# A change to a kernel

A Trainium2 kernel in raw Bass. Each change is traced through the code before it is run; then its result is given, and at the end why.

## The inputs

From the reference program:

~~~python
kernel_name = 'mk_macaron_d2_jaxref_r8_0972d0'
~~~

The reference program's inputs, by name, type and shape:

~~~text
L0_attn_u: float32 [1, 2048, 512]
L0_attn_Lambda_ri: float32 [64, 2]
L0_attn_p_ri: float32 [64, 2]
L0_attn_q_ri: float32 [64, 2]
L0_attn_Vc_ri: float32 [64, 64, 2]
L0_attn_Ct_ri: float32 [1, 64, 2]
L0_attn_Bp: float32 [64, 1]
L0_attn_D: float32 [1]
L0_attn_log_step: float32 [1]
L0_ffn_qweight: int32 [512, 384]
L0_ffn_weight_scale: float32 [512, 1]
L0_ffn_weight_zero_point: float32 [512, 1]
L0_ffn_bias: float32 [512]
L1_attn_Lambda_ri: float32 [64, 2]
L1_attn_p_ri: float32 [64, 2]
L1_attn_q_ri: float32 [64, 2]
L1_attn_Vc_ri: float32 [64, 64, 2]
L1_attn_Ct_ri: float32 [1, 64, 2]
L1_attn_Bp: float32 [64, 1]
L1_attn_D: float32 [1]
L1_attn_log_step: float32 [1]
L1_ffn_W_gate: float32 [1376, 512]
L1_ffn_W_up: float32 [1376, 512]
L1_ffn_W_down: float32 [512, 1376]
~~~

## The kernel

This version passes the check below.

~~~python
from contextlib import ExitStack
import numpy as np
import concourse.bass as bass
from concourse import mybir
F32 = mybir.dt.float32
F32R = mybir.dt.float32r
I32 = mybir.dt.int32
ALU = mybir.AluOpType
ACT = mybir.ActivationFunctionType
AX = mybir.AxisListType
P = 128
ROWS = 2048
D = 512
F = 1376
NS = 64
EPS = 1e-5
TILES = ROWS // P
KT = D // P
FT = (F + P - 1) // P
BLK = 4
STATS_AHEAD, RSTD_AHEAD, NORM_AHEAD, XT_AHEAD = 7, 6, 5, 4
SLOTS = 4
GATE0, UP0, DOWN0 = 0, KT * F, 2 * KT * F
WCOLS = DOWN0 + FT * D
CHUNK = 520
NCHUNK = WCOLS // CHUNK
EARLY_CHUNKS = 28
assert NCHUNK * CHUNK == WCOLS
HALF = KT // 2
(LAM_R, LAM_I, P_R, P_I, Q_R, Q_I, CT_R, CT_I, LOGSTEP, D_0, D_1) = range(11)
VC0 = 12
BP0 = VC0 + 2 * NS
IDENT, CAUSAL, TWIST_C1, TWIST_S, TWIST_C2 = 0, P, 2 * P, 4 * P, 6 * P
NPLUS = 8 * P
FOLD = NPLUS + 2 * KT
TABCOLS = FOLD + HALF
PARCOLS = BP0 + NS
def chunks_up_to(col):
    return -(-col // CHUNK)
def fwidth(f):
    return min(P, F - f * P)
def build(nc, x_in, params, qweight, qshift, qrows, qbias, wffn, cos_in, sin_in, omega_in, table_in, out):
    with ExitStack() as ctx:
        cursor = [(nc.sbuf_base + 31) // 32 * 32]
        counter = [0]
        def sb(name, shape, dt):
            size = int(np.prod(shape[1:])) * 4
            t = nc.alloc_sbuf_tensor_at(name, shape, dt, offset=cursor[0])
            at = cursor[0]
            cursor[0] += (size + 31) // 32 * 32
            return t, at
        def overlay(name, shape, dt, at):
            return nc.alloc_sbuf_tensor_at(name, shape, dt, offset=at)
        def sem(name):
            return ctx.enter_context(nc.semaphore(name))
        Wh, wh_at = sb("ffn_w_hi", [P, WCOLS], F32R)
        Wl, wl_at = sb("ffn_w_lo", [P, WCOLS], F32R)
        X, _ = sb("x_rows", [P, TILES, D], F32)
        TOEh, _ = sb("toeplitz_hi", [P, 2, D], F32R)
        TOEl, _ = sb("toeplitz_lo", [P, 2, D], F32R)
        XTh, _ = sb("xt_hi", [P, KT, SLOTS, P], F32R)
        XTl, _ = sb("xt_lo", [P, KT, SLOTS, P], F32R)
        LN, _ = sb("normalised", [P, SLOTS, D], F32)
        Hh, h_at = sb("hidden_hi", [P, 2, D], F32R)
        Hl, _ = sb("hidden_lo", [P, 2, D], F32R)
        G, _ = sb("gated", [P, 2, CHUNK], F32)
        ident, _ = sb("identity", [P, P], F32)
        bnst, _ = sb("bn_stats", [P, SLOTS, 6], F32)
        mv, _ = sb("mean_var", [P, SLOTS, 2], F32)
        veps, _ = sb("var_eps", [P, SLOTS, 1], F32)
        rstd, _ = sb("rstd", [P, SLOTS, 1], F32)
        nmr, _ = sb("minus_mean_rstd", [P, SLOTS, 1], F32)
        mneg, _ = sb("minus_mean", [P, SLOTS, 1], F32)
        consts, _ = sb("constant_columns", [P, 5], F32)
        assert cursor[0] <= nc.sbuf_usable_end, (cursor[0], nc.sbuf_usable_end)
        tail = EARLY_CHUNKS * CHUNK * 4
        Qh = overlay("dequant_hi", [P, KT, D], F32R, h_at)
        Ql = overlay("dequant_lo", [P, KT, D], F32R, wl_at + tail)
        biasB = overlay("half_bias", [P, D], F32, wh_at + tail)
        sc = [wh_at]
        def scratch(name, shape, dt=F32):
            t = overlay(name, shape, dt, sc[0])
            sc[0] += (int(np.prod(shape[1:])) * 4 + 31) // 32 * 32
            return t
        par = scratch("s4_params", [P, PARCOLS])
        cosT = scratch("cos_table", [P, HALF, D])
        sinT = scratch("sin_table", [P, HALF, D])
        om = scratch("omega_terms", [P, 3, D])
        tab = scratch("small_tables", [P, TABCOLS])
        qraw = scratch("q_raw", [P, KT, D], I32)
        qsh = scratch("q_shift", [P, 1], I32)
        wq = scratch("dequant_f32", [P, KT, D])
        assert sc[0] <= wh_at + tail
        sc[0] = wl_at
        zsB = scratch("zero_point_and_scale_rows", [P, 2, D])
        den_r = scratch("den_r", [P, D])
        den_i = scratch("den_i", [P, D])
        mag = scratch("den_abs2", [P, D])
        tmp = scratch("den_tmp", [P, D])
        Rr = scratch("inv_den_r", [P, D])
        Ri = scratch("inv_den_i", [P, D])
        bprod = scratch("b_products", [P, 2, NS])
        vec = scratch("b_and_p", [P, 2, 2])
        part = scratch("numer_parts", [P, 4, 2])
        small = scratch("s4_small", [P, 16])
        num_r = scratch("numer_r", [P, 2, 2])
        num_i = scratch("numer_i", [P, 2, 2])
        rhs1 = scratch("cauchy_rhs_re", [P, 2, 8])
        rhs2 = scratch("cauchy_rhs_im", [P, 2, 8])
        kk = scratch("cauchy_sums", [P, KT, 2, 8])
        cm = scratch("complex_work", [P, 16, KT, 2])
        at_r = scratch("at_roots_r", [P, KT, 2])
        at_i = scratch("at_roots_i", [P, KT, 2])
        fold = scratch("folded_roots", [P, 6, HALF, 2])
        tw = scratch("twist_tmp", [P, 2, P])
        A1 = scratch("twisted_1", [P, 2, HALF, P])
        A2 = scratch("twisted_2", [P, 2, HALF, P])
        toe = scratch("toeplitz_f32", [P, 2, D])
        assert sc[0] <= wl_at + tail
        front = [ctx.enter_context(nc.psum_tensor(f"front{i}", [P, D], F32)) for i in range(4)]
        acc = [ctx.enter_context(nc.psum_tensor(f"acc{i}", [P, D], F32)) for i in range(BLK)]
        params_in = sem("params_in")
        omega_in_sem = sem("omega_in")
        quant_in = [sem("quant_in_0"), sem("quant_in_1")]
        rows_in = sem("zero_point_scale_in")
        bias_in = sem("bias_in")
        ident_in = sem("ident_in")
        tables_in = sem("tables_in")
        waves_in = sem("cos_sin_in")
        x_in_sem = [sem(f"x_in_{g}") for g in range(TILES // BLK)]
        chunk_in = [sem("chunk_in_even"), sem("chunk_in_odd")]
        chunk_hi = sem("chunk_hi")
        split_by_pool = sem("split_by_pool")
        split_by_dve = sem("split_by_dve")
        setup_dve = sem("setup_dve")
        setup_pool = sem("setup_pool")
        b_ready = sem("b_ready")
        numer_ready = sem("numer_ready")
        coef_ready = sem("coef_ready")
        den_scaled = sem("den_scaled")
        den_ready = sem("den_ready")
        den_squared = sem("den_squared")
        mag_ready = sem("mag_ready")
        den_recip = sem("den_recip")
        inv_den_ready = sem("inv_den_ready")
        cauchy_ready = sem("cauchy_ready")
        twisted_ready = sem("twisted_ready")
        toeplitz_sum = sem("toeplitz_sum")
        toe_ready = sem("toe_ready")
        toe_hi = sem("toe_hi")
        toe_split = sem("toe_split")
        dequant_ready = sem("dequant_ready")
        dequant_hi = sem("dequant_hi")
        dequant_split = sem("dequant_split")
        bias_ready = sem("bias_ready")
        scale_halved = sem("scale_halved")
        const_ready = sem("const_ready")
        stats_raw = sem("stats_raw")
        stats_ready = sem("stats_ready")
        eps_added = sem("eps_added")
        rstd_made = sem("rstd_made")
        mean_negated = sem("mean_negated")
        rstd_ready = sem("rstd_ready")
        norm_done = sem("norm_done")
        transposed = sem("transposed")
        xt_hi_done = sem("xt_hi_done")
        xt_ready = sem("xt_ready")
        bias_added = sem("bias_added")
        acc_ready = sem("acc_ready")
        x_updated = sem("x_updated")
        gate_ready = sem("gate_ready")
        up_ready = sem("up_ready")
        silu_done = sem("silu_done")
        prod_done = sem("prod_done")
        hid_hi_done = sem("hid_hi_done")
        hid_ready = sem("hid_ready")
        down_done = sem("down_done")
        stored = sem("stored")
        block = ctx.enter_context(nc.Block())
        x_v = x_in.rearrange("o (t p) d -> p (o t) d", p=P)
        out_v = out.rearrange("o (t p) d -> p (o t) d", p=P)
        LIGHT = {0: ("quant", 0), 1: ("conv", 0), 2: ("quant", 0), 4: ("conv", 1)}
        POOL_CHUNKS = TILES
        WEIGHT_VISITS = {1: ((0, TILES, 1, 0),),
                         2: ((0, TILES - SLOTS, 1, POOL_CHUNKS), (TILES - SLOTS, TILES, 0, 0))}
        NO_WEIGHTS = ((0, TILES, 0, 0),)
        BLOCKS_BEFORE = {3: 0, 5: TILES // BLK}
        BIAS_BEFORE = {0: 0, 2: TILES}
        def sum_bank(stage, s):
            return (s + 2) % BLK if stage < 3 else s
        def x_tile(t, ahead=0):
            if isinstance(t, int):
                at = (t + ahead) % TILES
                return X[:, at:at + 1, :].rearrange("p o d -> p (o d)")
            return X[:, bass.ds((t + ahead) % TILES if ahead else t, 1), :].rearrange("p o d -> p (o d)")
        def stats_step(dve, v0, t, s, ahead=0):
            slot = (s + ahead) % SLOTS
            v = v0 + t + ahead
            if v0 or v >= TILES:
                dve.wait_ge(x_updated, v - TILES + 1)
            elif t % BLK == 0 or ahead:
                dve.wait_ge(x_in_sem[v // BLK], 16)
            if v0 or v >= SLOTS:
                dve.wait_ge(norm_done, v - SLOTS + 1)
            nc.vector.bn_stats(bnst[:, slot, :], x_tile(t, ahead)).then_inc(stats_raw, 1)
        def stats_halves_written(dve, v0, t, ahead=0):
            dve.wait_ge(stats_raw, v0 + t + ahead + 1)
        def aggregate_step(s, ahead=0):
            slot = (s + ahead) % SLOTS
            nc.vector.bn_aggr(mv[:, slot, :], bnst[:, slot, :]).then_inc(stats_ready, 1)
        def rstd_step(pool, v0, t, s, ahead=0):
            slot = (s + ahead) % SLOTS
            v = v0 + t + ahead
            pool.wait_ge(stats_ready, v + 1)
            nc.gpsimd.tensor_tensor(mneg[:, slot, :], mv[:, slot, 0:1], consts[:, 2:3], ALU.mult).then_inc(mean_negated, 1)
            nc.gpsimd.tensor_tensor(veps[:, slot, :], mv[:, slot, 1:2], consts[:, 0:1], ALU.add).then_inc(eps_added, 1)
            pool.wait_ge(eps_added, v + 1)
            nc.gpsimd.tensor_tensor(rstd[:, slot, :], veps[:, slot, :], consts[:, 1:2], ALU.pow).then_inc(rstd_made, 1)
            pool.wait_ge(rstd_made, v + 1)
            pool.wait_ge(mean_negated, v + 1)
            nc.gpsimd.tensor_tensor(nmr[:, slot, :], mneg[:, slot, :], rstd[:, slot, :], ALU.mult).then_inc(rstd_ready, 1)
        def norm_step(act, v0, t, s, ahead=0):
            slot = (s + ahead) % SLOTS
            v = v0 + t + ahead
            if v0 or v >= SLOTS:
                act.wait_ge(transposed, v - SLOTS + 1)
            act.wait_ge(rstd_ready, v + 1)
            nc.scalar.activation(LN[:, slot, :], x_tile(t, ahead), ACT.Identity, bias=nmr[:, slot, :],
                                 scale=rstd[:, slot, :]).then_inc(norm_done, 1)
        def transpose_step(pe, v0, t, s, ahead=0):
            slot = (s + ahead) % SLOTS
            pe.wait_ge(norm_done, v0 + t + ahead + 1)
            for j in range(KT):
                last = nc.tensor.transpose(front[slot][:, j * P:(j + 1) * P],
                                           LN[:, slot, j * P:(j + 1) * P], ident[:])
            last.then_inc(transposed, 1)
        def bank(slot):
            return front[slot][:, :].rearrange("p (j r) -> p j r", j=KT)
        def xt_hi_step(act, v0, t, s, ahead=0):
            slot = (s + ahead) % SLOTS
            act.wait_ge(transposed, v0 + t + ahead + 1)
            nc.scalar.activation(XTh[:, :, slot, :], bank(slot), ACT.Copy).then_inc(xt_hi_done, 1)
        def xt_lo_step(dve, v0, t, s, ahead=0):
            slot = (s + ahead) % SLOTS
            dve.wait_ge(xt_hi_done, v0 + t + ahead + 1)
            nc.vector.tensor_tensor(XTl[:, :, slot, :], bank(slot), XTh[:, :, slot, :].bitcast(F32),
                                    ALU.subtract).then_inc(xt_ready, 1)
        def update_step(dve, v0, t, a, scale):
            dve.wait_ge(acc_ready, v0 + t + 1)
            xt = x_tile(t)
            if scale == 1.0:
                nc.vector.tensor_tensor(xt, acc[a][:], xt, ALU.add).then_inc(x_updated, 1)
            else:
                nc.vector.scalar_tensor_tensor(out=xt, in0=acc[a][:], scalar=scale, in1=xt,
                                               op0=ALU.mult, op1=ALU.add).then_inc(x_updated, 1)
        @block.sync
        def _(sp):
            sp.dma_start(par[:], params).then_inc(params_in, 16)
            sp.dma_start(X[:, 0:BLK, :], x_v[:, 0:BLK, :]).then_inc(x_in_sem[0], 16)
            sp.dma_start(ident[:], table_in[:, IDENT:IDENT + P]).then_inc(ident_in, 16)
            sp.dma_start(qsh[:], qshift).then_inc(rows_in, 16)
            sp.dma_start(zsB[:], qrows.partition_broadcast(P)).then_inc(rows_in, 16)
            for h in range(HALF):
                js = slice(2 * h, 2 * h + 2)
                sp.dma_start(qraw[:, js, :], qweight[:, js, :]).then_inc(quant_in[h], 16)
            sp.dma_start(om[:], omega_in.partition_broadcast(P)).then_inc(omega_in_sem, 16)
            sp.dma_start(X[:, BLK:2 * BLK, :], x_v[:, BLK:2 * BLK, :]).then_inc(x_in_sem[1], 16)
            sp.dma_start(biasB[:], qbias.partition_broadcast(P)).then_inc(bias_in, 16)
            sp.dma_start(tab[:], table_in).then_inc(tables_in, 16)
            sp.dma_start(X[:, 2 * BLK:3 * BLK, :], x_v[:, 2 * BLK:3 * BLK, :]).then_inc(x_in_sem[2], 16)
            sp.dma_start(cosT[:], cos_in).then_inc(waves_in, 16)
            sp.dma_start(sinT[:], sin_in).then_inc(waves_in, 16)
            sp.dma_start(X[:, 3 * BLK:4 * BLK, :], x_v[:, 3 * BLK:4 * BLK, :]).then_inc(x_in_sem[3], 16)
            def load_chunk(c, parity):
                cols = bass.ds(c * CHUNK, CHUNK)
                sp.dma_start(G[:, parity, :], wffn[:, cols]).then_inc(chunk_in[parity], 16)
            load_chunk(0, 0)
            load_chunk(1, 1)
            with sp.Fori(1, POOL_CHUNKS // 2 + 1) as pair:
                for parity in range(2):
                    sp.wait_ge(split_by_pool, pair * 2 + parity - 1)
                    load_chunk(pair * 2 + parity, parity)
            with sp.Fori(1, (NCHUNK - POOL_CHUNKS) // 2) as pair:
                for parity in range(2):
                    sp.wait_ge(split_by_dve, pair * 2 + parity - 1)
                    load_chunk(POOL_CHUNKS + pair * 2 + parity, parity)
            for b in range(TILES // BLK - 1):
                sp.wait_ge(x_updated, 5 * TILES + (b + 1) * BLK)
                sp.dma_start(out_v[:, b * BLK:(b + 1) * BLK, :], X[:, b * BLK:(b + 1) * BLK, :]).then_inc(stored, 16)
            for t in range(TILES - BLK, TILES):
                sp.wait_ge(x_updated, 5 * TILES + t + 1)
                sp.dma_start(out_v[:, t:t + 1, :], X[:, t:t + 1, :]).then_inc(stored, 16)
            sp.wait_ge(stored, 16 * (TILES // BLK - 1 + BLK))
        @block.gpsimd
        def _(pool):
            TT = nc.gpsimd.tensor_tensor
            values = (EPS, -0.5, -1.0, float(np.e), 2.0)
            for i, value in enumerate(values):
                nc.gpsimd.memset(consts[:, i:i + 1], value).then_inc(const_ready, 1)
            nc.gpsimd.memset(rhs1[:], 0.0).then_inc(const_ready, 1)
            nc.gpsimd.memset(rhs2[:], 0.0).then_inc(const_ready, 1)
            pool.wait_ge(const_ready, len(values) + 2)
            minus, euler, two = consts[:, 2:3], consts[:, 3:4], consts[:, 4:5]
            chain = [0]
            def link(ins):
                chain[0] += 1
                ins.then_inc(setup_pool, 1)
                pool.wait_ge(setup_pool, chain[0])
            def col(c):
                return par[:, c:c + 1]
            pool.wait_ge(params_in, 16)
            a2, nlr, nli, nal, inv, neg = (small[:, i:i + 1] for i in (1, 2, 3, 8, 9, 10))
            TT(nlr, col(LAM_R), minus, ALU.mult)
            TT(nli, col(LAM_I), minus, ALU.mult)
            link(TT(neg, col(LOGSTEP), minus, ALU.mult))
            link(TT(inv, euler, neg, ALU.pow))
            link(TT(a2, inv, two, ALU.mult))
            link(TT(inv, a2, col(LAM_R), ALU.add))
            TT(nal, inv, minus, ALU.mult).then_inc(coef_ready, 1)
            for t in range(SLOTS):
                rstd_step(pool, 0, t, t)
            for j in range(KT):
                pool.wait_ge(dequant_hi, j + 1)
                TT(Ql[:, j, :], wq[:, j, :], Qh[:, j, :].bitcast(F32), ALU.subtract).then_inc(dequant_split, 1)
            for t in range(SLOTS, RSTD_AHEAD):
                rstd_step(pool, 0, t, t % SLOTS)
            def bias_step(v0, t):
                pool.wait_ge(norm_done, v0 + t + 1)
                nc.gpsimd.tensor_tensor(x_tile(t), x_tile(t), biasB[:], ALU.add).then_inc(bias_added, 1)
            def chunk_lo_step(c, parity):
                pool.wait_ge(chunk_hi, c + 1)
                cols = bass.ds(c * CHUNK, CHUNK)
                nc.gpsimd.tensor_tensor(Wl[:, cols], G[:, parity, :], Wh[:, cols].bitcast(F32),
                                        ALU.subtract).then_inc(split_by_pool, 1)
            numerators_at = 1
            def numerators():
                pool.wait_ge(b_ready, 1)
                for a, (ur, ui) in enumerate(((CT_R, CT_I), (Q_R, Q_I))):
                    wide = lambda c: col(c).to_broadcast([P, 2])
                    TT(part[:, 0, :], vec[:, 0, :], wide(ur), ALU.mult)
                    TT(part[:, 1, :], vec[:, 1, :], wide(ui), ALU.mult)
                    TT(part[:, 2, :], vec[:, 1, :], wide(ur), ALU.mult)
                    link(TT(part[:, 3, :], vec[:, 0, :], wide(ui), ALU.mult))
                    TT(num_r[:, a, :], part[:, 0, :], part[:, 1, :], ALU.add)
                    link(TT(num_i[:, a, :], part[:, 2, :], part[:, 3, :], ALU.subtract))
                pool.wait_ge(rstd_ready, numerators_at + RSTD_AHEAD + 1)
                for layer in range(2):
                    rows = slice(layer * NS, layer * NS + NS)
                    nr = num_r[rows, :, :].rearrange("p a b -> p (a b)")
                    ni = num_i[rows, :, :].rearrange("p a b -> p (a b)")
                    nc.gpsimd.tensor_copy(rhs1[rows, layer, 0:4], nr).then_inc(numer_ready, 1)
                    nc.gpsimd.tensor_copy(rhs1[rows, layer, 4:8], ni).then_inc(numer_ready, 1)
                    nc.gpsimd.tensor_copy(rhs2[rows, layer, 0:4], ni).then_inc(numer_ready, 1)
                    TT(rhs2[rows, layer, 4:8], nr, minus[rows, :].to_broadcast([NS, 4]), ALU.mult).then_inc(numer_ready, 1)
                    pool.wait_ge(numer_ready, (layer + 1) * 4)
            def invert(c):
                cols = slice(c * P, (c + 1) * P)
                pool.wait_ge(den_recip, c + 1)
                TT(Rr[:, cols], den_r[:, cols], tmp[:, cols], ALU.mult).then_inc(inv_den_ready, 1)
                TT(Ri[:, cols], den_i[:, cols], tmp[:, cols], ALU.mult).then_inc(inv_den_ready, 1)
            pool.wait_ge(bias_ready, 1)
            for t in range(TILES):
                bias_step(0, t)
                rstd_step(pool, 0, t, t % SLOTS, RSTD_AHEAD)
                if t == numerators_at:
                    numerators()
                if t == 2:
                    pool.wait_ge(den_squared, 2)
                    TT(mag[:], mag[:], tmp[:], ALU.add).then_inc(mag_ready, 1)
                if t in range(4, 4 + KT):
                    invert(t - 4)
            def light(stage, first, last, chunks, chunk0):
                kind, _ = LIGHT[stage]
                v0 = stage * TILES
                with pool.Fori(first // SLOTS, last // SLOTS) as grp:
                    t = grp * SLOTS
                    for s in range(SLOTS):
                        if kind == "quant":
                            bias_step(v0, t + s)
                        rstd_step(pool, v0, t + s, s, RSTD_AHEAD)
                        for i in range(chunks):
                            c = s * chunks + i
                            chunk_lo_step(chunk0 + t * chunks + c, c % 2)
            for run in WEIGHT_VISITS[1]:
                light(1, *run)
            light(2, *NO_WEIGHTS[0])
            def ffn(stage, first, last):
                v0 = stage * TILES
                with pool.Fori(first // SLOTS, last // SLOTS) as grp:
                    t = grp * SLOTS
                    for s in range(BLK):
                        rstd_step(pool, v0, t + s, s, RSTD_AHEAD)
            ffn(3, 0, TILES)
            light(4, *NO_WEIGHTS[0])
            ffn(5, 0, TILES - BLK)
        @block.scalar
        def _(act):
            def chunk_hi_step(c, parity):
                act.wait_ge(chunk_in[parity], 16 * (c // 2 + 1) if isinstance(c, int) else c * 8 + 16 - 8 * parity)
                cols = bass.ds(c * CHUNK, CHUNK)
                nc.scalar.activation(Wh[:, cols], G[:, parity, :], ACT.Copy).then_inc(chunk_hi, 1)
            def den_scale():
                act.wait_ge(coef_ready, 1)
                act.wait_ge(omega_in_sem, 16)
                nc.scalar.activation(den_r[:], om[:, 0, :], ACT.Copy, scale=small[:, 1:2]).then_inc(den_scaled, 1)
                nc.scalar.activation(den_i[:], om[:, 2, :], ACT.Copy, scale=small[:, 8:9]).then_inc(den_scaled, 1)
            def den_square():
                act.wait_ge(den_ready, 2)
                nc.scalar.activation(mag[:], den_r[:], ACT.Square).then_inc(den_squared, 1)
                nc.scalar.activation(tmp[:], den_i[:], ACT.Square).then_inc(den_squared, 1)
            def toe_round(layer):
                act.wait_ge(toe_ready, layer + 1)
                nc.scalar.activation(TOEh[:, layer, :], toe[:, layer, :], ACT.Copy).then_inc(toe_hi, 1)
            def dequant_round(j):
                act.wait_ge(dequant_ready, j + 1)
                nc.scalar.activation(Qh[:, j, :], wq[:, j, :], ACT.Copy).then_inc(dequant_hi, 1)
            act.wait_ge(rows_in, 32)
            nc.scalar.activation(zsB[:, 1, :], zsB[:, 1, :], ACT.Copy, scale=0.5).then_inc(scale_halved, 1)
            norm_step(act, 0, 0, 0)
            norm_step(act, 0, 1, 1)
            for j in range(KT):
                dequant_round(j)
                xt_hi_step(act, 0, j, j)
                if j < 2:
                    norm_step(act, 0, j + 2, j + 2)
            norm_step(act, 0, SLOTS, 0)
            act.wait_ge(bias_in, 16)
            nc.scalar.activation(biasB[:], biasB[:], ACT.Copy, scale=0.5).then_inc(bias_ready, 1)
            den_scale()
            def visit(v0, t, s):
                act.wait_ge(acc_ready, v0 + t + 1)
                xt_hi_step(act, v0, t, s, XT_AHEAD)
                norm_step(act, v0, t, s, NORM_AHEAD)
            for t in range(TILES):
                visit(0, t, t % SLOTS)
                if t == 1:
                    den_square()
                if t in (13, 14):
                    toe_round(t - 13)
            def light(stage, first, last, chunks, chunk0):
                v0 = stage * TILES
                with act.Fori(first // SLOTS, last // SLOTS) as grp:
                    t = grp * SLOTS
                    for s in range(SLOTS):
                        visit(v0, t + s, s)
                        if chunks and stage == 1:
                            act.wait_ge(toe_split, 2)
                        for i in range(chunks):
                            c = s * chunks + i
                            chunk_hi_step(chunk0 + t * chunks + c, c % 2)
            for stage in WEIGHT_VISITS:
                for run in WEIGHT_VISITS[stage]:
                    light(stage, *run)
            act.wait_ge(acc_ready, 3 * TILES)
            act.wait_ge(bias_added, 2 * TILES)
            for c in range(EARLY_CHUNKS, NCHUNK):
                chunk_hi_step(c, c % 2)
            def ffn(stage, first, last, ahead=True):
                v0 = stage * TILES
                k0 = BLOCKS_BEFORE[stage]
                with act.Fori(first // SLOTS, last // SLOTS) as grp:
                    t = grp * SLOTS
                    for f in range(FT):
                        m = fwidth(f)
                        n = (k0 * FT + f) + grp * FT
                        act.wait_ge(gate_ready, n + 1)
                        if stage == 3:
                            if f < 2:
                                act.wait_ge(split_by_dve, NCHUNK - POOL_CHUNKS)
                        if stage != 3 or f >= 2:
                            act.wait_ge(hid_ready, n - 1)
                        nc.scalar.activation(G[:m, f % 2, 0:D], front[2 * (f % 2)][:m, :], ACT.Silu
                                             ).then_inc(silu_done, 1)
                        act.wait_ge(prod_done, n + 1)
                        if f == 1:
                            act.wait_ge(acc_ready, v0 + t)
                        elif f >= 2:
                            act.wait_ge(down_done, (FT - 1) * (k0 + grp) + f - 1)
                        elif stage == 5:
                            act.wait_ge(down_done, (FT - 1) * (k0 + grp))
                        nc.scalar.activation(Hh[:m, f % 2, :], G[:m, f % 2, 0:D], ACT.Copy).then_inc(hid_hi_done, 1)
                        if 3 <= f < 6 and ahead:
                            norm_step(act, v0, t + f - 3, f - 3, NORM_AHEAD)
                    for s in range(BLK):
                        if ahead:
                            xt_hi_step(act, v0, t + s, s, XT_AHEAD)
                    if ahead:
                        norm_step(act, v0, t + 3, 3, NORM_AHEAD)
            ffn(3, 0, TILES)
            light(4, *NO_WEIGHTS[0])
            ffn(5, 0, TILES - BLK)
            ffn(5, TILES - BLK, TILES, ahead=False)
        @block.vector
        def _(dve):
            chain = [0]
            def link(ins):
                chain[0] += 1
                ins.then_inc(setup_dve, 1)
                dve.wait_ge(setup_dve, chain[0])
            V = nc.vector
            def col(c):
                return par[:, c:c + 1]
            nlr, nli = small[:, 2:3], small[:, 3:4]
            dve.wait_ge(params_in, 16)
            vc = par[:, VC0:VC0 + 2 * NS].rearrange("p (c m) -> p c m", c=2)
            bp = par[:, BP0:BP0 + NS].unsqueeze(1).to_broadcast([P, 2, NS])
            V.tensor_copy(vec[:, 0, 1:2], col(P_R))
            V.tensor_copy(vec[:, 1, 1:2], col(P_I))
            link(V.tensor_tensor(bprod[:], vc, bp, ALU.mult))
            V.tensor_reduce(vec[:, :, 0:1], bprod[:], AX.X, ALU.add).then_inc(b_ready, 1)
            for t in range(SLOTS):
                stats_step(dve, 0, t, t)
                stats_halves_written(dve, 0, t)
                aggregate_step(t)
            dve.wait_ge(rows_in, 32)
            dve.wait_ge(scale_halved, 1)
            def dequantise(j):
                dve.wait_ge(quant_in[j // 2], 16)
                link(V.tensor_scalar(qraw[:, j, :], qraw[:, j, :], qsh[:, 0:1], 63,
                                     ALU.logical_shift_right, ALU.bitwise_and))
                link(V.tensor_tensor(wq[:, j, :], qraw[:, j, :], zsB[:, 0, :], ALU.subtract))
                V.tensor_tensor(wq[:, j, :], wq[:, j, :], zsB[:, 1, :], ALU.mult).then_inc(dequant_ready, 1)
            def early_stats(t):
                stats_step(dve, 0, t, t % SLOTS)
                stats_halves_written(dve, 0, t)
                aggregate_step(t % SLOTS)
            dequantise(0)
            dequantise(1)
            xt_lo_step(dve, 0, 0, 0)
            dequantise(2)
            xt_lo_step(dve, 0, 1, 1)
            dequantise(3)
            early_stats(SLOTS)
            xt_lo_step(dve, 0, 2, 2)
            xt_lo_step(dve, 0, 3, 3)
            for t in range(SLOTS + 1, STATS_AHEAD):
                early_stats(t)
            def denominators_re():
                dve.wait_ge(den_scaled, 2)
                link(V.scalar_tensor_tensor(out=den_r[:], in0=om[:, 1, :], scalar=nlr, in1=den_r[:],
                                            op0=ALU.mult, op1=ALU.add))
                V.scalar_tensor_tensor(out=den_r[:], in0=om[:, 2, :], scalar=col(LAM_I), in1=den_r[:],
                                       op0=ALU.mult, op1=ALU.add).then_inc(den_ready, 1)
            def denominators_im():
                V.scalar_tensor_tensor(out=den_i[:], in0=om[:, 1, :], scalar=nli, in1=den_i[:],
                                       op0=ALU.mult, op1=ALU.add).then_inc(den_ready, 1)
            def reciprocal(c):
                cols = slice(c * P, (c + 1) * P)
                dve.wait_ge(mag_ready, 1)
                V.reciprocal(tmp[:, cols], mag[:, cols]).then_inc(den_recip, 1)
            def k(a, b, ri):
                return kk[:, :, :, 4 * ri + 2 * a + b]
            n = [tab[:, NPLUS + ri * KT:NPLUS + (ri + 1) * KT].unsqueeze(2).to_broadcast([P, KT, 2]) for ri in range(2)]
            w = [cm[:, i] for i in range(16)]
            def cmul(o_r, o_i, ar, ai, br, bi):
                V.tensor_tensor(w[12], ar, br, ALU.mult)
                V.tensor_tensor(w[13], ai, bi, ALU.mult)
                V.tensor_tensor(w[14], ar, bi, ALU.mult)
                link(V.tensor_tensor(w[15], ai, br, ALU.mult))
                V.tensor_tensor(o_r, w[12], w[13], ALU.subtract)
                link(V.tensor_tensor(o_i, w[14], w[15], ALU.add))
            def resolvent():
                dve.wait_ge(cauchy_ready, 1)
                dve.wait_ge(tables_in, 16)
                link(V.tensor_copy(kk[:].rearrange("p c l e -> p (c l e)"), acc[2][:, 0:KT * 16]))
                cmul(w[0], w[1], k(1, 1, 0), k(1, 1, 1), n[0], n[1])
                link(V.tensor_scalar(w[0], w[0], 1.0, None, ALU.add))
                V.tensor_tensor(w[2], w[0], w[0], ALU.mult)
                link(V.tensor_tensor(w[3], w[1], w[1], ALU.mult))
                link(V.tensor_tensor(w[2], w[2], w[3], ALU.add))
                link(V.reciprocal(w[3], w[2]))
                V.tensor_tensor(w[0], w[0], w[3], ALU.mult)
                link(V.scalar_tensor_tensor(out=w[1], in0=w[1], scalar=-1.0, in1=w[3], op0=ALU.mult, op1=ALU.mult))
            def roots():
                cmul(w[4], w[5], k(0, 1, 0), k(0, 1, 1), k(1, 0, 0), k(1, 0, 1))
                cmul(w[6], w[7], w[4], w[5], n[0], n[1])
                cmul(w[8], w[9], w[6], w[7], w[0], w[1])
                V.tensor_tensor(w[10], k(0, 0, 0), w[8], ALU.subtract)
                link(V.tensor_tensor(w[11], k(0, 0, 1), w[9], ALU.subtract))
                V.tensor_scalar(at_r[:], w[10], 2.0 / D, None, ALU.mult)
                link(V.tensor_scalar(at_i[:], w[11], 2.0 / D, None, ALU.mult))
            even, odd = fold[:, 4], fold[:, 5]
            def fold_roots():
                apart = tab[:, FOLD:FOLD + HALF].unsqueeze(2).to_broadcast([P, HALF, 2])
                r, r_, i, i_ = at_r[:, 0:HALF], at_r[:, HALF:KT], at_i[:, 0:HALF], at_i[:, HALF:KT]
                V.tensor_tensor(fold[:, 0], r_, apart, ALU.mult)
                link(V.tensor_tensor(fold[:, 1], i, i_, ALU.subtract))
                V.tensor_tensor(even, r, fold[:, 0], ALU.add)
                V.tensor_tensor(fold[:, 2], fold[:, 1], apart, ALU.mult)
                link(V.tensor_tensor(fold[:, 3], r_, fold[:, 0], ALU.subtract))
                link(V.tensor_tensor(odd, fold[:, 2], fold[:, 3], ALU.add))
            def twist(layer):
                for c in range(HALF):
                    e, o = even[:, c, layer:layer + 1], odd[:, c, layer:layer + 1]
                    c1, sn, c2 = (tab[:, at + c * P:at + (c + 1) * P] for at in (TWIST_C1, TWIST_S, TWIST_C2))
                    V.tensor_scalar(tw[:, 0, :], sn, o, None, ALU.mult)
                    link(V.tensor_scalar(tw[:, 1, :], c2, o, None, ALU.mult))
                    V.scalar_tensor_tensor(out=A1[:, layer, c, :], in0=c1, scalar=e, in1=tw[:, 0, :],
                                           op0=ALU.mult, op1=ALU.add)
                    last = V.scalar_tensor_tensor(out=A2[:, layer, c, :], in0=sn, scalar=e, in1=tw[:, 1, :],
                                                  op0=ALU.mult, op1=ALU.subtract)
                    if c < HALF - 1:
                        link(last)
                last.then_inc(twisted_ready, 1)
            def strip(layer):
                dve.wait_ge(toeplitz_sum, layer + 1)
                link(V.tensor_copy(toe[:, layer, :], acc[2 + layer][:]))
                link(V.tensor_tensor(toe[:, layer, 0:P], toe[:, layer, 0:P], tab[:, CAUSAL:CAUSAL + P], ALU.mult))
                V.scalar_tensor_tensor(out=toe[:, layer, 0:P], in0=tab[:, IDENT:IDENT + P], scalar=col(D_0 + layer),
                                       in1=toe[:, layer, 0:P], op0=ALU.mult, op1=ALU.add).then_inc(toe_ready, 1)
            def strip_lo(layer):
                dve.wait_ge(toe_hi, layer + 1)
                V.tensor_tensor(TOEl[:, layer, :], toe[:, layer, :], TOEh[:, layer, :].bitcast(F32),
                                ALU.subtract).then_inc(toe_split, 1)
            def visit(v0, t, s, biased, a):
                stats_step(dve, v0, t, s, STATS_AHEAD)
                if biased is not None:
                    dve.wait_ge(bias_added, biased)
                stats_halves_written(dve, v0, t, STATS_AHEAD)
                update_step(dve, v0, t, a, 1.0)
                xt_lo_step(dve, v0, t, s, XT_AHEAD)
                aggregate_step(s, STATS_AHEAD)
            for t in range(TILES):
                visit(0, t, t % SLOTS, t + 1, t % 2)
                if t == 0:
                    denominators_re()
                if t == 1:
                    denominators_im()
                if t in range(3, 3 + KT):
                    reciprocal(t - 3)
                if t == 8:
                    resolvent()
                if t == 9:
                    roots()
                if t == 10:
                    fold_roots()
                    twist(0)
                if t == 11:
                    twist(1)
                if t in (14, 15):
                    strip_lo(t - 14)
                if t in (13, 14):
                    strip(t - 13)
            def chunk_lo_step(c, parity):
                dve.wait_ge(chunk_hi, c + 1)
                cols = bass.ds(c * CHUNK, CHUNK)
                V.tensor_tensor(Wl[:, cols], G[:, parity, :], Wh[:, cols].bitcast(F32),
                                ALU.subtract).then_inc(split_by_dve, 1)
            def light(stage, first, last, chunks, chunk0):
                kind, _ = LIGHT[stage]
                v0 = stage * TILES
                with dve.Fori(first // SLOTS, last // SLOTS) as grp:
                    t = grp * SLOTS
                    for s in range(SLOTS):
                        visit(v0, t + s, s, BIAS_BEFORE[stage] + t + s + 1 if kind == "quant" else None, sum_bank(stage, s))
                        for i in range(chunks):
                            c = s * chunks + i
                            chunk_lo_step(chunk0 + t * chunks + c, c % 2)
            def ffn(stage, first, last, ahead=True):
                v0 = stage * TILES
                k0 = BLOCKS_BEFORE[stage]
                with dve.Fori(first // SLOTS, last // SLOTS) as grp:
                    t = grp * SLOTS
                    for f in range(FT):
                        m = fwidth(f)
                        n_ = (k0 * FT + f) + grp * FT
                        dve.wait_ge(up_ready, n_ + 1)
                        dve.wait_ge(silu_done, n_ + 1)
                        g = G[:m, f % 2, 0:D]
                        V.tensor_tensor(g, front[2 * (f % 2) + 1][:m, :], g, ALU.mult).then_inc(prod_done, 1)
                        if 2 <= f < 6 and ahead:
                            stats_step(dve, v0, t + f - 2, f - 2, STATS_AHEAD)
                            stats_halves_written(dve, v0, t + f - 2, STATS_AHEAD)
                        dve.wait_ge(hid_hi_done, n_ + 1)
                        V.tensor_tensor(Hl[:m, f % 2, :], g, Hh[:m, f % 2, :].bitcast(F32),
                                        ALU.subtract).then_inc(hid_ready, 1)
                        if 2 <= f < 6 and ahead:
                            aggregate_step(f - 2, STATS_AHEAD)
                    for s in range(BLK):
                        if ahead:
                            xt_lo_step(dve, v0, t + s, s, XT_AHEAD)
                    for s in range(BLK):
                        update_step(dve, v0, t + s, s, 0.5)
            light(1, *NO_WEIGHTS[0])
            for run in WEIGHT_VISITS[2]:
                light(2, *run)
            for c in range(EARLY_CHUNKS, NCHUNK):
                chunk_lo_step(c, c % 2)
            ffn(3, 0, TILES)
            light(4, *NO_WEIGHTS[0])
            ffn(5, 0, TILES - BLK)
            ffn(5, TILES - BLK, TILES, ahead=False)
        @block.tensor
        def _(pe):
            T = nc.tensor
            pe.wait_ge(ident_in, 16)
            for t in range(XT_AHEAD):
                transpose_step(pe, 0, t, t)
            def products(stage, s, a):
                kind, layer = LIGHT[stage]
                for j in range(KT):
                    if kind == "quant":
                        wh, wl, lo = Qh[:, j, :], Ql[:, j, :], 0
                        if stage == 0:
                            pe.wait_ge(dequant_split, j + 1)
                    else:
                        wh, wl, lo = TOEh[:, layer, 0:D - j * P], TOEl[:, layer, 0:D - j * P], j * P
                    o = acc[a][:, lo:D]
                    xh, xl = XTh[:, j, s, :], XTl[:, j, s, :]
                    T.matmul(o, xh, wh, start=(j == 0), stop=False)
                    T.matmul(o, xh, wl, start=False, stop=False)
                    last = T.matmul(o, xl, wh, start=False, stop=(j == KT - 1))
                last.then_inc(acc_ready, 1)
            def cauchy():
                pe.wait_ge(inv_den_ready, 2 * KT)
                pe.wait_ge(numer_ready, 8)
                for c in range(KT):
                    o = acc[2][:, c * 16:(c + 1) * 16]
                    T.matmul(o, Rr[:, c * P:(c + 1) * P], rhs1[:].rearrange("p l e -> p (l e)"), start=True, stop=False)
                    last = T.matmul(o, Ri[:, c * P:(c + 1) * P], rhs2[:].rearrange("p l e -> p (l e)"),
                                    start=False, stop=True)
                last.then_inc(cauchy_ready, 1)
            def toeplitz(layer):
                pe.wait_ge(twisted_ready, layer + 1)
                pe.wait_ge(waves_in, 32)
                for c in range(HALF):
                    T.matmul(acc[2 + layer][:], A1[:, layer, c, :], cosT[:, c, :], start=(c == 0), stop=False)
                    last = T.matmul(acc[2 + layer][:], A2[:, layer, c, :], sinT[:, c, :], start=False,
                                    stop=(c == HALF - 1))
                last.then_inc(toeplitz_sum, 1)
            for t in range(TILES):
                pe.wait_ge(xt_ready, t + 1)
                if t >= 2:
                    pe.wait_ge(x_updated, t - 1)
                products(0, t % SLOTS, t % 2)
                transpose_step(pe, 0, t, t % SLOTS, XT_AHEAD)
                if t == 8:
                    cauchy()
                if t == 12:
                    toeplitz(0)
                    toeplitz(1)
            def light(stage):
                kind, layer = LIGHT[stage]
                v0 = stage * TILES
                with pe.Fori(0, TILES // SLOTS) as grp:
                    t = grp * SLOTS
                    for s in range(SLOTS):
                        v = v0 + t + s
                        pe.wait_ge(xt_ready, v + 1)
                        if kind == "conv":
                            pe.wait_ge(toe_split, layer + 1)
                        pe.wait_ge(x_updated, v - SLOTS + 1)
                        if stage == 1 and s == 1:
                            pe.wait_ge(toe_ready, 2)
                        products(stage, s, sum_bank(stage, s))
                        transpose_step(pe, v0, t + s, s, XT_AHEAD)
            def ffn(stage, first, last_t, ahead=True):
                v0 = stage * TILES
                k0 = BLOCKS_BEFORE[stage]
                with pe.Fori(first // SLOTS, last_t // SLOTS) as grp:
                    t = grp * SLOTS
                    def gate_up(f):
                        m = fwidth(f)
                        for which, w0, done in ((0, GATE0, gate_ready), (1, UP0, up_ready)):
                            o = front[2 * (f % 2) + which][:m, :]
                            for j in range(KT):
                                cols = slice(w0 + j * F + f * P, w0 + j * F + f * P + m)
                                xh = XTh[:, j, :, :].rearrange("p s r -> p (s r)")
                                xl = XTl[:, j, :, :].rearrange("p s r -> p (s r)")
                                T.matmul(o, Wh[:, cols], xh, start=(j == 0), stop=False)
                                T.matmul(o, Wh[:, cols], xl, start=False, stop=False)
                                last = T.matmul(o, Wl[:, cols], xh, start=False, stop=(j == KT - 1))
                            last.then_inc(done, 1)
                    def down(f):
                        m = fwidth(f)
                        cols = slice(DOWN0 + f * D, DOWN0 + (f + 1) * D)
                        pe.wait_ge(hid_ready, (k0 * FT + f + 1) + grp * FT)
                        if stage == 3:
                            pe.wait_ge(split_by_dve, chunks_up_to(DOWN0 + (f + 1) * D) - POOL_CHUNKS)
                        if f == 0:
                            pe.wait_ge(x_updated, v0 + t)
                        for r in range(BLK):
                            hh, hl = Hh[:m, f % 2, r * P:(r + 1) * P], Hl[:m, f % 2, r * P:(r + 1) * P]
                            T.matmul(acc[r][:], hh, Wh[:m, cols], start=(f == 0), stop=False)
                            T.matmul(acc[r][:], hh, Wl[:m, cols], start=False, stop=False)
                            last = T.matmul(acc[r][:], hl, Wh[:m, cols], start=False, stop=(f == FT - 1))
                            if f == FT - 1:
                                last.then_inc(acc_ready, 1)
                        if f < FT - 1:
                            last.then_inc(down_done, 1)
                    for f in range(FT):
                        if f == 0:
                            pe.wait_ge(xt_ready, v0 + t + BLK)
                            if stage == 3:
                                pe.wait_ge(split_by_pool, POOL_CHUNKS)
                                pe.wait_ge(split_by_dve, chunks_up_to(DOWN0) - POOL_CHUNKS)
                        if f >= 2:
                            pe.wait_ge(prod_done, (k0 * FT + f - 1) + grp * FT)
                        gate_up(f)
                        if f > 0:
                            down(f - 1)
                    if ahead:
                        pe.wait_ge(prod_done, (k0 * FT + FT) + grp * FT)
                        for s in range(BLK):
                            transpose_step(pe, v0, t + s, s, XT_AHEAD)
                    down(FT - 1)
            light(1)
            light(2)
            ffn(3, 0, TILES)
            light(4)
            ffn(5, 0, TILES - BLK)
            ffn(5, TILES - BLK, TILES, ahead=False)
def constants():
    half = D // 2
    w = np.arange(half)
    d = np.arange(D)
    rows = lambda a: a.reshape(-1, P, a.shape[-1]).transpose(1, 0, 2)
    f = lambda a: np.ascontiguousarray(a, dtype=np.float32)
    ang = 2 * np.pi * ((w[:, None] * d[None, :]) % D) / D
    cos, sin = np.cos(ang), np.sin(ang)
    freq = np.concatenate([w, np.concatenate([[half], D - w[1:]])])
    th = 2 * np.pi * freq / D
    wr, wi = np.cos(th), -np.sin(th)
    wi[freq == half] = 0.0
    c1, sn, c2 = cos[:, :P].copy(), sin[:, :P].copy(), cos[:, :P].copy()
    alternate = 1.0 - 2.0 * (d % 2)
    sin[0] = alternate
    c2[0] = -alternate[:P]
    apart = np.ones((half, 1))
    apart[0] = 0.0
    j, e = np.arange(P)[:, None], np.arange(P)[None, :]
    flat = lambda a: rows(a).reshape(P, -1)
    table = np.concatenate([e == j, e >= j, flat(c1), flat(sn), flat(c2),
                            flat((1 + wr)[:, None]), flat(wi[:, None]), flat(apart)], axis=1)
    return {
        "cos_in": f(rows(cos)), "sin_in": f(rows(sin)), "omega_in": f(np.stack([1 - wr, 1 + wr, wi])),
        "table_in": f(table), "qshift": np.tile(np.array([0, 6, 0, 0], np.int32), P // 4).reshape(P, 1),
    }
def layout(inp):
    a = {n: np.asarray(v) for n, v in inp.items()}
    rows = []
    for layer in ("L0", "L1"):
        g = lambda n: a[f"{layer}_attn_{n}"]
        col = lambda v: np.broadcast_to(v.reshape(-1, 1), (NS, 1))
        rows.append(np.concatenate([
            g("Lambda_ri"), g("p_ri"), g("q_ri"), g("Ct_ri").reshape(NS, 2), col(g("log_step")),
            col(a["L0_attn_D"]), col(a["L1_attn_D"]), col(np.zeros(1, np.float32)),
            g("Vc_ri").transpose(0, 2, 1).reshape(NS, 2 * NS),
            np.broadcast_to(g("Bp").reshape(1, NS), (NS, NS))], axis=1))
    k = np.arange(D)
    q = a["L0_ffn_qweight"].T[3 * (k // 4) + np.array([0, 0, 1, 2])[k % 4]]
    tiles = lambda w: w.reshape(KT, P, -1).transpose(1, 0, 2).reshape(P, -1)
    down = np.zeros((FT * P, D), np.float32)
    down[:F] = a["L1_ffn_W_down"].T
    down = down.reshape(FT, P, D).transpose(1, 0, 2).reshape(P, FT * D)
    wffn = np.concatenate([tiles(a["L1_ffn_W_gate"].T), tiles(a["L1_ffn_W_up"].T), down], axis=1)
    c = np.ascontiguousarray
    return {
        "x_in": c(a["L0_attn_u"]), "params": c(np.concatenate(rows, axis=0)),
        "qweight": c(q.reshape(KT, P, D).transpose(1, 0, 2)),
        "qrows": c(np.stack([a["L0_ffn_weight_zero_point"].reshape(D), a["L0_ffn_weight_scale"].reshape(D)])),
        "qbias": c(a["L0_ffn_bias"]), "wffn": c(wffn),
    } | constants()
_INS = ["x_in", "params", "qweight", "qshift", "qrows", "qbias", "wffn", "cos_in", "sin_in", "omega_in", "table_in"]
def kernel(**inputs):
    import concourse.bacc as _bacc
    from concourse.bass_utils import run_bass_kernel_spmd as _run
    nc = _bacc.Bacc("TRN2", target_bir_lowering=False, num_devices=1)
    arrays = layout(inputs)
    args = [nc.dram_tensor(n, arrays[n].shape, mybir.dt.from_np(arrays[n].dtype), kind="ExternalInput").ap()
            for n in _INS]
    args.append(nc.dram_tensor("out", (1, ROWS, D), F32, kind="ExternalOutput").ap())
    build(nc, *args)
    r = _run(nc, [arrays], core_ids=[0])
    return r.results[0]["out"]
~~~

## The check

Each version is built for the chip and then run in the instruction-level simulator with its race detector on. The run must end, and the outputs must be finite and agree with the reference within bounds. A version can fail by a data race, a semaphore race, a deadlock, NaN or inf, wrong values, a read of memory that it has not written, or a refusal by the build. The simulator fills memory that was never written with NaN and refuses most reads of bytes that still belong to an earlier tile.

## Change 1, to the kernel above

~~~diff
--- before.py
+++ after.py
@@ -127,7 +127,8 @@
         ident_in = sem("ident_in")
         tables_in = sem("tables_in")
         waves_in = sem("cos_sin_in")
-        x_in_sem = [sem(f"x_in_{g}") for g in range(TILES // BLK)]
+        x_first_in = [sem("x_in_tiles_0_1"), sem("x_in_tiles_2_3")]
+        x_in_sem = {g: sem(f"x_in_{g}") for g in range(1, TILES // BLK)}
         chunk_in = [sem("chunk_in_even"), sem("chunk_in_odd")]
         chunk_hi = sem("chunk_hi")
         split_by_pool = sem("split_by_pool")
@@ -198,7 +199,9 @@
             v = v0 + t + ahead
             if v0 or v >= TILES:
                 dve.wait_ge(x_updated, v - TILES + 1)
-            elif t % BLK == 0 or ahead:
+            elif v < BLK:
+                dve.wait_ge(x_first_in[v // 2], 16)
+            else:
                 dve.wait_ge(x_in_sem[v // BLK], 16)
             if v0 or v >= SLOTS:
                 dve.wait_ge(norm_done, v - SLOTS + 1)
@@ -256,13 +259,15 @@
         @block.sync
         def _(sp):
             sp.dma_start(par[:], params).then_inc(params_in, 16)
-            sp.dma_start(X[:, 0:BLK, :], x_v[:, 0:BLK, :]).then_inc(x_in_sem[0], 16)
-            sp.dma_start(ident[:], table_in[:, IDENT:IDENT + P]).then_inc(ident_in, 16)
-            sp.dma_start(qsh[:], qshift).then_inc(rows_in, 16)
-            sp.dma_start(zsB[:], qrows.partition_broadcast(P)).then_inc(rows_in, 16)
             for h in range(HALF):
-                js = slice(2 * h, 2 * h + 2)
-                sp.dma_start(qraw[:, js, :], qweight[:, js, :]).then_inc(quant_in[h], 16)
+                two = slice(2 * h, 2 * h + 2)
+                sp.dma_start(X[:, two, :], x_v[:, two, :]).then_inc(x_first_in[h], 16)
+                if h == 0:
+                    sp.dma_start(qsh[:], qshift).then_inc(rows_in, 16)
+                    sp.dma_start(zsB[:], qrows.partition_broadcast(P)).then_inc(rows_in, 16)
+                sp.dma_start(qraw[:, two, :], qweight[:, two, :]).then_inc(quant_in[h], 16)
+                if h == 0:
+                    sp.dma_start(ident[:], table_in[:, IDENT:IDENT + P]).then_inc(ident_in, 16)
             sp.dma_start(om[:], omega_in.partition_broadcast(P)).then_inc(omega_in_sem, 16)
             sp.dma_start(X[:, BLK:2 * BLK, :], x_v[:, BLK:2 * BLK, :]).then_inc(x_in_sem[1], 16)
             sp.dma_start(biasB[:], qbias.partition_broadcast(P)).then_inc(bias_in, 16)
@@ -322,7 +327,9 @@
             for j in range(KT):
                 pool.wait_ge(dequant_hi, j + 1)
                 TT(Ql[:, j, :], wq[:, j, :], Qh[:, j, :].bitcast(F32), ALU.subtract).then_inc(dequant_split, 1)
-            for t in range(SLOTS, RSTD_AHEAD):
+                if j == KT - 2:
+                    rstd_step(pool, 0, SLOTS, 0)
+            for t in range(SLOTS + 1, RSTD_AHEAD):
                 rstd_step(pool, 0, t, t % SLOTS)
             def bias_step(v0, t):
                 pool.wait_ge(norm_done, v0 + t + 1)
@@ -508,12 +515,6 @@
             V.tensor_copy(vec[:, 1, 1:2], col(P_I))
             link(V.tensor_tensor(bprod[:], vc, bp, ALU.mult))
             V.tensor_reduce(vec[:, :, 0:1], bprod[:], AX.X, ALU.add).then_inc(b_ready, 1)
-            for t in range(SLOTS):
-                stats_step(dve, 0, t, t)
-                stats_halves_written(dve, 0, t)
-                aggregate_step(t)
-            dve.wait_ge(rows_in, 32)
-            dve.wait_ge(scale_halved, 1)
             def dequantise(j):
                 dve.wait_ge(quant_in[j // 2], 16)
                 link(V.tensor_scalar(qraw[:, j, :], qraw[:, j, :], qsh[:, 0:1], 63,
@@ -524,13 +525,19 @@
                 stats_step(dve, 0, t, t % SLOTS)
                 stats_halves_written(dve, 0, t)
                 aggregate_step(t % SLOTS)
+            early_stats(0)
+            early_stats(1)
+            dve.wait_ge(rows_in, 32)
+            dve.wait_ge(scale_halved, 1)
             dequantise(0)
+            early_stats(2)
+            early_stats(3)
             dequantise(1)
             xt_lo_step(dve, 0, 0, 0)
             dequantise(2)
             xt_lo_step(dve, 0, 1, 1)
+            early_stats(SLOTS)
             dequantise(3)
-            early_stats(SLOTS)
             xt_lo_step(dve, 0, 2, 2)
             xt_lo_step(dve, 0, 3, 3)
             for t in range(SLOTS + 1, STATS_AHEAD):
~~~

### Trace

1. The diff, hunk by hunk:
   - Semaphores: `x_in_sem[0]` is replaced by `x_first_in[0]` and `x_first_in[1]`. `x_in_sem` becomes a dict with keys 1, 2, 3.
   - `stats_step`: it picks `x_first_in[v // 2]` for v < 4 and otherwise `x_in_sem[v // BLK]`. Its stage-0 wait no longer depends on `t % BLK`.
   - SP: the X load of tiles 0..3 is split in two, and `qsh`, `zsB`, `qraw` and `ident` are reordered around the halves.
   - Pool: `rstd_step` for tile 4 moves into the `Ql` loop at j = 2. The following loop starts at 5.
   - DVE, removal: the four-tile stats loop goes, along with the `rows_in` and `scale_halved` waits.
   - DVE, addition: `early_stats(0..3)` wraps `dequantise(0)`, the two waits return, and `early_stats(4)` goes before `dequantise(3)`.

2. Names and keys. Does any use of `x_in_sem[0]` survive? SP uses keys 1, 2 and 3, while `stats_step` reaches the dict only with v ≥ 4. In stage 0, v runs over 0..6 (early), then t + 7 = 7..15, giving keys 1, 1, 1, then 1 for 7, 2 for 8..11 and 3 for 12..15. From t = 9, v is 16 and the `x_updated` branch is taken. For the symbolic `t` of a Fori loop, v0 is at least 16, so `if v0 or ...` ends the test before `v < BLK` could see a register value. The semaphore count grows by one. The printed list is well under the 256 that the Trainium skill (Trainium Kernel Development and Optimization) gives per core.

3. SP loads. For h = 0, `two` is 0:2: X tiles 0..1 go to `x_first_in[0]`, then `qsh` and `zsB` on `rows_in`, `qraw` 0..1 on `quant_in[0]`, and `ident`. For h = 1, X 2..3 goes to `x_first_in[1]` and `qraw` 2..3 to `quant_in[1]`. Every byte loaded before is still loaded, once. The skill's DMA page warns that two DMAs in flight on one semaphore can satisfy a partial count. Each new X half has its own semaphore with total 16. `rows_in` still has two DMAs but is waited at the full total, 32, by both ACT and DVE. `ident` is read by PE after `pe.wait_ge(ident_in, 16)`, so its later issue only delays PE. SP waits on nothing before these loads.

4. Who touches X tiles 0..3 without waiting for the DMA itself? ACT `norm_step` for tile 0 waits `rstd_ready` 1, which follows `stats_ready` 1, whose `bn_aggr` comes after `x_first_in[0]` ≥ 16 on DVE. Tile 2 needs `rstd_ready` 3, hence `stats_ready` 3, hence DVE's `x_first_in[1]`. Pool's `bias_step` waits `norm_done` t + 1, which inherits that order. Each tile's chain goes through the semaphore of its own half.

5. DVE startup by hand.
   - `early_stats(0)`, `(1)`: `stats_raw` 1, 2 with waits 1, 2; `stats_ready` 1, 2.
   - Waits for `rows_in` 32 and `scale_halved` 1, then `dequantise(0)` gives `dequant_ready` 1.
   - `early_stats(2)`, `(3)`: `stats_ready` 3, 4.
   - `dequantise(1)`, `xt_lo` 0, `dequantise(2)`, `xt_lo` 1.
   - `early_stats(4)`: waits `x_in_sem[1]` 16 and `norm_done` 1, giving `stats_ready` 5.
   - `dequantise(3)`, `xt_lo` 2, 3, then stats 5 and 6 waiting `norm_done` 2 and 3.

   Stats are still made in tile order 0..6, so every count names the same tile as before. The read of `bnst` by `bn_aggr` stays behind `stats_halves_written` of the same tile. `link` counts only `setup_dve` increments in program order, and stats steps add none, so its waits remain exact.

6. Do the moved waits still cover `zsB` and `qsh`? The first reader on DVE is `dequantise(0)`, with both waits directly in front. The ACT scaling of `zsB[:, 1, :]` waits `rows_in` 32 itself. `early_stats(0)` and `(1)`, now alone before those waits, read only X and `bnst`.

7. Can the new order deadlock? The suspect is Pool, whose `rstd_step` for tiles 2 and 3 now awaits stats made after `dequantise(0)`. ACT first scales `zsB` with no Pool dependency, so DVE passes `scale_halved`, and `dequantise(0)` needs only `quant_in[0]`. Stats 2 and 3 therefore come and Pool reaches `rstd_ready` 4. ACT does norm 0 and 1 on `rstd_ready` 1 and 2, `dequant_round(0)`, `xt_hi` 0, then norm 2, then `dequant_round(1)` from `dequantise(1)`, which precedes `xt_lo` 0. Then `xt_hi` 1 on `transposed` 2, and norm 3. DVE gets `xt_hi_done` 1, then 2.

8. The other end: Pool at j = 2 waits `dequant_hi` 3, from `dequantise(2)`, issued before `xt_lo` 1. Then `rstd_step` for tile 4 waits `stats_ready` 5. DVE's stats 4 sits after `xt_lo` 1 (needing `xt_hi_done` 2) and needs `norm_done` 1, both reached by ACT without `dequant_ready` 4. After it DVE makes `dequant_ready` 4, ACT gives `dequant_hi` 4, and Pool does j = 3. ACT's norm 4 waits `transposed` 1 and `rstd_ready` 5. Nothing in that chain returns to Pool's j = 3. PE in tile 0 waits `dequant_split` 4, reached afterwards. No cycle appears.

9. Slot reuse, pulled earlier: tile 4 rewrites slot 0 of `bnst`, `mv`, `mneg`, `veps`, `rstd` and `nmr`. ACT norm 0 reads `rstd` and `nmr`. DVE waits `norm_done` 1 before stats 4, and Pool's writes follow `stats_ready` 5, so the read is finished. Pool's reads of `mv` slot 0 ended before `rstd_ready` 1, since it waits both `eps_added` and `mean_negated` before the last product, and norm 0 follows that. The internal counts for v = 4 are `eps_added` 5, `rstd_made` 5 and `mean_negated` 5. Exactly tiles 0..3 preceded it, so they can be met only by tile 4's own increments. The next loop does v = 5 alone, as RSTD_AHEAD is 6, and the main loop begins at v = 6. No tile is skipped or doubled.

10. Neighbours in the Pool loop: `Ql[:, j, :]` reads `wq` and `Qh` after `dequant_hi` j + 1, and `rstd_step` shares no bytes with these. `dequant_split` still counts to 4 in j order. `wq` is later overwritten through `Wh` only by ACT's chunk rounding in stage 1, after `acc_ready` 17 and `toe_split` 2. PE's stage 0 products needed `dequant_split` 4 first, so Pool's reads are over. No compute operand's shape or dtype and no tensor's allocation changes.

11. Weighing. The order changes keep every count tied to the same producer and each moved wait ahead of its reader. The riskiest new access is Pool's early rewrite of slot 0 of `rstd` and `nmr` for tile 4. It is closed by `dve.wait_ge(norm_done, v - SLOTS + 1)` followed by `pool.wait_ge(stats_ready, v + 1)`. The next riskiest, tiles 2 and 3 of X, is closed by `dve.wait_ge(x_first_in[v // 2], 16)`. The forecast is a pass.

Verdict before the run: it passes the check (chance of passing: 95 in 100).

### Result

The version passed the check.

## Why change 1 passed

A near version failed with a semaphore race:

~~~text
SemaphoreRace: DVE (I-1848) waits for semaphore $109 x_in_0 >= 16, which can be met by SP (I-107) (incremented it to 16) and also by SP (I-112) (incremented it to 32): on hardware the wait may pass after either.
~~~

From that version to this one:

~~~diff
--- before.py
+++ after.py
@@ -128,5 +128,6 @@
         tables_in = sem("tables_in")
         waves_in = sem("cos_sin_in")
-        x_in_sem = [sem(f"x_in_{g}") for g in range(TILES // BLK)]
+        x_first_in = [sem("x_in_tiles_0_1"), sem("x_in_tiles_2_3")]
+        x_in_sem = {g: sem(f"x_in_{g}") for g in range(1, TILES // BLK)}
         chunk_in = [sem("chunk_in_even"), sem("chunk_in_odd")]
         chunk_hi = sem("chunk_hi")
@@ -200,5 +201,5 @@
                 dve.wait_ge(x_updated, v - TILES + 1)
             elif v < BLK:
-                dve.wait_ge(x_in_sem[0], 16 * (v // 2 + 1))
+                dve.wait_ge(x_first_in[v // 2], 16)
             else:
                 dve.wait_ge(x_in_sem[v // BLK], 16)
@@ -261,5 +262,5 @@
             for h in range(HALF):
                 two = slice(2 * h, 2 * h + 2)
-                sp.dma_start(X[:, two, :], x_v[:, two, :]).then_inc(x_in_sem[0], 16)
+                sp.dma_start(X[:, two, :], x_v[:, two, :]).then_inc(x_first_in[h], 16)
                 if h == 0:
                     sp.dma_start(qsh[:], qshift).then_inc(rows_in, 16)
@@ -327,5 +328,7 @@
                 pool.wait_ge(dequant_hi, j + 1)
                 TT(Ql[:, j, :], wq[:, j, :], Qh[:, j, :].bitcast(F32), ALU.subtract).then_inc(dequant_split, 1)
-            for t in range(SLOTS, RSTD_AHEAD):
+                if j == KT - 2:
+                    rstd_step(pool, 0, SLOTS, 0)
+            for t in range(SLOTS + 1, RSTD_AHEAD):
                 rstd_step(pool, 0, t, t % SLOTS)
             def bias_step(v0, t):
@@ -534,6 +537,6 @@
             dequantise(2)
             xt_lo_step(dve, 0, 1, 1)
+            early_stats(SLOTS)
             dequantise(3)
-            early_stats(SLOTS)
             xt_lo_step(dve, 0, 2, 2)
             xt_lo_step(dve, 0, 3, 3)
~~~

The change could most easily have broken where the load of X tiles 0..3 becomes two DMAs. In the near version both halves incremented `x_in_sem[0]`, and the wait was `dve.wait_ge(x_in_sem[0], 16 * (v // 2 + 1))`, so tiles 0 and 1 waited for 16 of a possible 32. SP issues both halves with no wait between them. The message names this: the DVE wait on `x_in_0 >= 16` can be met by I-107 (to 16) and by I-112 (to 32).

The deciding rule comes from the message and from the Trainium skill (DMA: Bandwidth & Descriptors): two DMAs in flight on one semaphore can fill a partial count together, so each needs its own unless every wait asks for the full total.

Here `.then_inc(x_first_in[h], 16)` gives each half one semaphore, and `dve.wait_ge(x_first_in[v // 2], 16)` waits for its full total. `rows_in` still carries two DMAs, but its waiters ask for 32, the full total.

The early `rstd_step(pool, 0, SLOTS, 0)` holds because nothing that DVE waits for up to `early_stats(SLOTS)` comes from Pool's own j = 3 work. That would also be so after `dequantise(3)`, which waits for nothing from Pool; standing before it only puts the stats earlier in DVE's order. It overwrites slot 0 only after `norm_done` 1. The near version lacked both moves, and its message is about neither.

On a chip. No chip run of this version is shown, and a pass in the simulator leaves that open.

The trace in hindsight. The forecast was right. Step 3 decided it: each X half has "its own semaphore with total 16", which is what the near version lacked. Steps 7 to 9 close the order and slot questions of the moved Pool and DVE work.

Step 10 has one false statement: `wq` is overwritten "only by ACT's chunk rounding in stage 1". `wq` occupies bytes 27552 to 35744 from `wh_at`, and a chunk is 2080 bytes, so chunks 13 to 17 cover it. Stage 1 rounds chunks 0 to 15; chunks 16 and 17 are rounded in stage 2. The conclusion stands, since stage 2 is later still.

The pass settles, for the simulator, the doubts about deadlock and slot reuse.

To carry over. When one DMA load is split into pieces that are in flight together, check that each piece has its own semaphore, or that every waiter asks for the full total of the shared one.
